# A change to a kernel

A Trainium2 kernel in raw Bass. Each change is traced through the code before it is run; then its result is given, and at the end why.

## The inputs

From the reference program:

~~~python
kernel_name = 'mk_dlrm_tower_d1_rec_r8_418a2e'
~~~

The reference program's inputs, by name, type and shape:

~~~text
dense_ctx: float32 [2048, 16]
ids: int32 [2048, 32]
tbl_0: float32 [1000, 16]
tbl_1: float32 [125000, 16]
tbl_2: float32 [12500, 16]
tbl_3: float32 [1000, 16]
tbl_4: float32 [1000, 16]
tbl_5: float32 [1250, 16]
tbl_6: float32 [125000, 16]
tbl_7: float32 [125000, 16]
tbl_8: float32 [12500, 16]
tbl_9: float32 [1000, 16]
tbl_10: float32 [125000, 16]
tbl_11: float32 [12500, 16]
tbl_12: float32 [1250, 16]
tbl_13: float32 [12500, 16]
tbl_14: float32 [1250, 16]
tbl_15: float32 [125000, 16]
tbl_16: float32 [1250, 16]
tbl_17: float32 [12500, 16]
tbl_18: float32 [1000, 16]
tbl_19: float32 [1250, 16]
tbl_20: float32 [1000, 16]
tbl_21: float32 [1000, 16]
tbl_22: float32 [12500, 16]
tbl_23: float32 [125000, 16]
tbl_24: float32 [12500, 16]
tbl_25: float32 [12500, 16]
tbl_26: float32 [125000, 16]
tbl_27: float32 [1000, 16]
tbl_28: float32 [12500, 16]
tbl_29: float32 [1250, 16]
tbl_30: float32 [1000, 16]
tbl_31: float32 [1250, 16]
W_top1: float32 [208, 512]
b_top1: float32 [512]
W_top2: float32 [512, 256]
b_top2: float32 [256]
W_top3: float32 [256, 1]
L0_rec_W0: float32 [32, 32, 64]
L0_rec_W1: float32 [32, 64, 64]
L0_rec_W2: float32 [32, 64, 64]
~~~

## The kernel

This version passes the check below.

~~~python
from contextlib import ExitStack
import concourse.bass as bass
from concourse import mybir
import numpy as np
ALU = mybir.AluOpType
ACT = mybir.ActivationFunctionType
AX_X = mybir.AxisListType.X
F32 = mybir.dt.float32
I32 = mybir.dt.int32
P = 128
FIELDS = 32
DIM = 16
K = 64
BATCH = 2048
Q = P // FIELDS
SB = 64
STEPS = BATCH // SB
COLS = SB * DIM
BLK = COLS // 2
XI = COLS // Q // DIM
TILES = BATCH // P
C0 = 5
CP = C0 - 1
CL = FIELDS * K // P
NT = CL // 2
NA = CP
POOL_CHUNK = NT - 1
CD = CL - 1
RING = 10
SP_QUADS, ACT_QUADS = (0, 1), (2, 3)
H1, H2 = 512, 256
DENSE = 16
TOP = K + DENSE
GROUPS_L1 = [(0, 3), (3, 2), (5, 2), (8, 3), (11, 3), (14, 2)]
GROUPS_L2 = [(0, 2), (2, 3), (5, 2), (8, 3), (11, 1), (12, 2), (14, 2)]
GROUPS_LAST = [(0, 2), (2, 3), (5, 2), (8, 3), (11, 1), (12, 2), (14, 1), (15, 1)]
A_USED = CD - (NT - NA)
POOL_AFTER_L1, POOL_AFTER_L2 = 9, 11
POOL_AFTER_L1_OF_0, POOL_AFTER_L2_OF_0 = 5, 14
L0_AFTER = 3
L0_OF_1_AFTER = 10, 13
L0_OF_2_AFTER = 7
GATHERED_BEFORE, THEN = 44, 4
MLP1_AFTER, MLP2_AFTER, MLP3_AFTER = 5, 5, 13
BUSY_BEFORE, BUSY_BETWEEN, BUSY_BEHIND = 4, 9, 6
BUSY_AT_END = 4, 2, 1
LATE_MLP1_AFTER, LATE_MLP2_AFTER, LATE_MLP3_AFTER = 6, 12, 1
def gathers_before(s):
    return min(GATHERED_BEFORE + XI * s, XI * STEPS)
def stored(s):
    return 32 * (s + 3)
def l0_by_dve(s):
    return min(2 * CP * (s + 1), 5 * CP)
def l0_by_pool(s):
    return CP * (s - 1) - CP // 2
def dve_slot(c):
    return c if c < POOL_CHUNK else c - 1
def dve_from(s, layer):
    if layer == 1:
        return max(0, 2 * CD * s - CD)
    return min(2 * CD * (s + 1), 2 * CD * STEPS - CD)
def pool_from(s, layer):
    if layer == 1:
        return max(0, 2 * s - 1)
    return min(2 * s + 2, 2 * STEPS - 1)
def build_kernel(nc, ids, table, first_row, dense_t, w0_mh, w0_hm, w1, w2, w_top1, b_top1, w_top2,
                 b_top2, w_top3, scratch, y):
    with ExitStack() as ctx:
        def sb(name, shape, dt=F32):
            return ctx.enter_context(nc.sbuf_tensor(name, shape, dt))
        def psum(name, shape, dt=F32):
            return ctx.enter_context(nc.psum_tensor(name, shape, dt))
        def sem(name):
            return ctx.enter_context(nc.semaphore(name))
        ids_s = sb("ids_s", [P, STEPS * XI], I32)
        first_s = sb("first_s", [P, 1], I32)
        x_rows = sb("x_rows", [P, 2, XI * DIM])
        spread = sb("spread", [P, 3, NT, COLS])
        q_tile = sb("q_tile", [P, COLS])
        p_dve = sb("p_dve", [P, RING, COLS])
        p_pool = sb("p_pool", [P, COLS])
        x_s = sb("x_s", [P, 2, COLS])
        p_l0 = sb("p_l0", [P, C0, COLS])
        out_l = sb("out_l", [P, 3, BLK])
        z = sb("z", [P, 2, 3, 2, SB // 2])
        z_all = sb("z_all", [P, 2, P])
        h1 = sb("h1", [P, H1 // P, P])
        h2 = sb("h2", [P, H2 // P, P])
        y_row = sb("y_row", [1, P])
        w0_b = sb("w0_b", [P, CP, K])
        w0_s = sb("w0_s", [P, C0, K])
        w1_s = sb("w1_s", [P, CL, K])
        w2_s = sb("w2_s", [P, CL, K])
        wt1 = sb("wt1", [P, 2, H1])
        wt2 = sb("wt2", [P, H1 // P, H2])
        wt3 = sb("wt3", [P, H2 // P])
        bt1 = sb("bt1", [P, H1 // P])
        bt2 = sb("bt2", [P, H2 // P])
        acc0 = psum("acc0", [P, BLK])
        acc1 = [psum(f"acc1_{u}", [P, BLK]) for u in range(2)]
        acc2 = psum("acc2", [P, BLK])
        xa = psum("xa", [P, COLS])
        xb = psum("xb", [P, COLS])
        ids_loaded = sem("ids_loaded")
        ids_rest_loaded = sem("ids_rest_loaded")
        w_loaded = sem("w_loaded")
        ids_ready = sem("ids_ready")
        w0_ready = sem("w0_ready")
        gathered = [sem(f"gathered{u}") for u in range(2)]
        x_stored = sem("x_stored")
        q_loaded = sem("q_loaded")
        half_gathered = [[sem(f"half{b}_of_step{s}_gathered") for b in range(2)] for s in range(2)]
        half_q_loaded = [[sem(f"half{b}_of_step{s}_q_loaded") for b in range(2)] for s in range(2)]
        half_a_loaded = [[sem(f"half{b}_of_step{s}_a_loaded") for b in range(2)] for s in range(2)]
        a_loaded = [sem(f"a_loaded{u}") for u in range(3)]
        b_loaded = [sem(f"b_loaded{u}") for u in range(3)]
        l0_made = sem("l0_made")
        l0_made_by_dve = sem("l0_made_by_dve")
        squares_made = sem("squares_made")
        l0_used = sem("l0_used")
        dve_made = sem("dve_made")
        dve_used = sem("dve_used")
        pool_made = sem("pool_made")
        pool_used = sem("pool_used")
        x1s_ready = sem("x1s_ready")
        x2s_ready = sem("x2s_ready")
        x1a_ready = sem("x1a_ready")
        x1b_ready = sem("x1b_ready")
        x2a_ready = sem("x2a_ready")
        x2b_ready = sem("x2b_ready")
        out_ready = [sem(f"out{n}_ready") for n in range(3)]
        z_made = [sem(f"z{n}_made") for n in range(3)]
        z_moved = sem("z_moved")
        dense_loaded = sem("dense_loaded")
        mlp_made = sem("mlp_made")
        mlp_done = sem("mlp_done")
        y_stored = sem("y_stored")
        CONSTS = [
            (w0_s[:, 0:CP, :], w0_mh[0:CP * P].rearrange("(c p) k -> p c k", p=P)),
            (w0_b[:], w0_hm.rearrange("(c p) k -> p c k", p=P)),
            (w0_s[0:FIELDS, CP, :], w0_mh[CP * P:]),
            (w1_s[:], w1.rearrange("(c p) k -> p c k", p=P)),
            (w2_s[:], w2.rearrange("(c p) k -> p c k", p=P)),
            (wt2[:], w_top2.rearrange("(c p) n -> p c n", p=P)),
            (wt3[:], w_top3), (bt1[:], b_top1), (bt2[:], b_top2),
            (wt1[:, 0, :], w_top1[0:P]), (wt1[0:TOP, 1, :], w_top1[P:]),
        ]
        LOADED = 16 * len(CONSTS)
        FIRST_IDS = 2 * XI
        block = ctx.enter_context(nc.Block())
        def load_tiles_by(engine, s, first_tile, n, quads, signal):
            for q in quads:
                o = Q * first_tile + q + 1
                first = scratch[s, o:o + 1, :]
                src = bass.AP(first.tensor, first.offset, [[COLS, FIELDS], [Q * COLS, n], [1, COLS]])
                engine.dma_start(spread[q * FIELDS:(q + 1) * FIELDS, s % 3, first_tile:first_tile + n, :],
                                 src).then_inc(signal, 16)
        def load_half_by(engine, s, b, quads):
            cols = slice(b * BLK, (b + 1) * BLK)
            for q in quads:
                engine.dma_start(q_tile[q * FIELDS:(q + 1) * FIELDS, cols],
                                 scratch[s, 0:FIELDS, cols]).then_inc(half_q_loaded[s][b], 16)
            for i, n, signal in ((0, NA, half_a_loaded[s][0]),) if b == 0 else \
                    ((0, NA // 2, half_a_loaded[s][1]), (NA // 2, NA - NA // 2, a_loaded[s])):
                for q in quads:
                    o = Q * i + q + 1
                    first = scratch[s, o:o + 1, cols]
                    src = bass.AP(first.tensor, first.offset, [[COLS, FIELDS], [Q * COLS, n], [1, BLK]])
                    engine.dma_start(spread[q * FIELDS:(q + 1) * FIELDS, s, i:i + n, cols],
                                     src).then_inc(signal, 16)
        @block.sync
        def _(sp):
            def store_half(s, b):
                sp.wait_ge(half_gathered[s][b], 16 * XI // 2)
                n = XI // 2 * DIM
                for first in 0, FIELDS:
                    dst = scratch[s, first:first + FIELDS, b * BLK:(b + 1) * BLK].rearrange(
                        "m (j n) -> m j n", j=Q)
                    sp.dma_start(dst, x_rows[:, s, b * n:(b + 1) * n]).then_inc(x_stored, 16)
            def store_x(s):
                sp.wait_ge(gathered[s % 2], 16 * XI * (s // 2))
                for first in 0, FIELDS:
                    dst = scratch[s, first:first + FIELDS, :].rearrange("m (j n) -> (m j) n", j=Q)
                    sp.dma_start(dst, x_rows[:, s % 2, :]).then_inc(x_stored, 16)
            def load_half(s, b, quads):
                load_half_by(sp, s, b, quads)
            def load_a(s):
                if s >= 3:
                    sp.wait_ge(dve_made, dve_from(s - 3, 2) + A_USED)
                sp.wait_ge(x_stored, stored(s))
                load_tiles_by(sp, s, 0, NA, range(Q), a_loaded[s % 3])
            def load_b(s, quads):
                if s >= 3:
                    sp.wait_ge(dve_made, dve_from(s - 3, 2) + CD)
                    sp.wait_ge(pool_made, pool_from(s - 3, 2) + 1)
                load_tiles_by(sp, s, NA, NT - NA, quads, b_loaded[s % 3])
            def q_is_free(s):
                if s >= 1:
                    sp.wait_ge(l0_made_by_dve, l0_by_dve(s - 1))
                    sp.wait_ge(squares_made, 2 * s)
                if s >= 3:
                    sp.wait_ge(l0_made, l0_by_pool(s - 1))
            def load_q(s):
                q_is_free(s)
                for q in range(Q):
                    sp.dma_start(q_tile[q * FIELDS:(q + 1) * FIELDS, :],
                                 scratch[s, 0:FIELDS, :]).then_inc(q_loaded, 16)
            sp.dma_start(ids_s[:, 0:FIRST_IDS], ids[:, 0:FIRST_IDS]).then_inc(ids_loaded, 16)
            sp.dma_start(first_s[:], first_row).then_inc(ids_loaded, 16)
            sp.dma_start(ids_s[:, FIRST_IDS:], ids[:, FIRST_IDS:]).then_inc(ids_rest_loaded, 16)
            for dst, src in CONSTS:
                sp.dma_start(dst, src).then_inc(w_loaded, 16)
            for b in range(2):
                store_half(0, b)
                sp.wait_ge(x_stored, 32 * (b + 1))
                load_half(0, b, SP_QUADS)
            load_b(0, SP_QUADS)
            store_half(1, 0)
            sp.wait_ge(x_stored, 96)
            q_is_free(1)
            load_half(1, 0, range(Q))
            store_half(1, 1)
            sp.wait_ge(x_stored, 128)
            load_half(1, 1, SP_QUADS)
            load_b(1, SP_QUADS)
            store_x(2)
            sp.wait_ge(x_stored, stored(2))
            load_q(2)
            load_a(2)
            for s in range(2, STEPS):
                load_b(s, range(Q))
                if s + 1 < STEPS:
                    store_x(s + 1)
                    load_a(s + 1)
                    load_q(s + 1)
        @block.gpsimd
        def _(pool):
            def gather(n):
                s, i = divmod(n, XI)
                if n == 0:
                    pool.wait_ge(ids_ready, 1)
                if n == FIRST_IDS:
                    pool.wait_ge(ids_ready, 2)
                if i == 0 and s >= 2:
                    pool.wait_ge(x_stored, stored(s - 2) if s >= 4 else 64 * (s - 1))
                nc.gpsimd.indirect_dma_start(
                    out=x_rows[:, s % 2, i * DIM:(i + 1) * DIM], out_offset=None, in_=table,
                    in_offset=bass.IndirectOffsetOnAxis(ap=ids_s[:, n:n + 1], axis=0),
                ).then_inc(half_gathered[s][i * 2 // XI] if s < 2 else gathered[s % 2], 16)
            def first_layer_products(s):
                pool.wait_ge(q_loaded, 16 * Q * (s - 1))
                pool.wait_ge(a_loaded[s % 3], 16 * Q * (s // 3 + 1))
                pool.wait_ge(l0_used, 2 * s)
                q = q_tile[:].rearrange("p (o n) -> p o n", o=1).broadcast_to([P, 2, COLS])
                for c in (0, 2) if s > 2 else (2,):
                    nc.gpsimd.tensor_tensor(p_l0[:, c:c + 2, :], spread[:, s % 3, c:c + 2, :],
                                            q, ALU.mult).then_inc(l0_made, 2)
            def product(s, layer):
                n = pool_from(s, layer)
                pool.wait_ge(x1s_ready if layer == 1 else x2s_ready, s + 1)
                if layer == 1:
                    pool.wait_ge(b_loaded[s % 3], 16 * Q * (s // 3 + 1))
                if n > 0:
                    pool.wait_ge(pool_used, n)
                nc.gpsimd.tensor_tensor(p_pool[:], spread[:, s % 3, POOL_CHUNK, :], x_s[:, layer - 1, :],
                                        ALU.mult).then_inc(pool_made, 1)
            def gathers(first, end):
                for n in range(min(first, XI * STEPS), min(end, XI * STEPS)):
                    gather(n)
            gathers(0, 3 * XI)
            product(0, 1)
            product(1, 1)
            gathers(3 * XI, gathers_before(1))
            for s in range(1, STEPS):
                n = gathers_before(s)
                if s + 1 < STEPS:
                    first_layer_products(s + 1)
                if s > 1:
                    gathers(n, n + THEN)
                product(s - 1, 2)
                gathers(n + THEN if s > 1 else n, n + 2 * THEN if s > 1 else n + THEN)
                if s + 1 < STEPS:
                    product(s + 1, 1)
                gathers(n + 2 * THEN if s > 1 else n + THEN, n + XI)
            product(STEPS - 1, 2)
        @block.scalar
        def _(act):
            def relu_a(acc, signal, halves=range(2)):
                for b in halves:
                    for to in 0, K:
                        last = nc.scalar.activation(xa[to:to + K, b * BLK:(b + 1) * BLK],
                                                    acc[b * K:(b + 1) * K, :], ACT.Relu)
                if halves[-1] == 1:
                    last.then_inc(signal, 1)
            def relu_b(acc, signal):
                for b in range(2):
                    lo, hi = acc[b * K:b * K + FIELDS, :], acc[b * K + FIELDS:(b + 1) * K, :]
                    for q in range(Q):
                        last = nc.scalar.activation(
                            xb[q * FIELDS:(q + 1) * FIELDS, b * BLK:(b + 1) * BLK],
                            hi if q % 2 == 0 else lo, ACT.Relu)
                last.then_inc(signal, 1)
            def relu_s(acc, layer, signal):
                for b in range(2):
                    for to in 0, K:
                        last = nc.scalar.activation(x_s[to:to + K, layer - 1, b * BLK:(b + 1) * BLK],
                                                    acc[b * K:(b + 1) * K, :], ACT.Relu)
                last.then_inc(signal, 1)
            def squares(s):
                act.wait_ge(q_loaded, 16 * Q * (s - 1))
                act.wait_ge(l0_used, 2 * s)
                nc.scalar.activation(p_l0[0:FIELDS, CP, :], q_tile[0:FIELDS, :],
                                     ACT.Square).then_inc(squares_made, 2)
            def half_squares(s, b):
                act.wait_ge(half_q_loaded[s][b], 16 * Q)
                if s > 0:
                    act.wait_ge(l0_used, 2 * s)
                cols = slice(b * BLK, (b + 1) * BLK)
                nc.scalar.activation(p_l0[0:FIELDS, CP, cols], q_tile[0:FIELDS, cols],
                                     ACT.Square).then_inc(squares_made, 1)
            def x1_a(s):
                if s == 1:
                    act.wait_ge(dve_made, POOL_CHUNK)
                if s >= 2:
                    act.wait_ge(dve_made, dve_from(s - 2, 2) + POOL_CHUNK)
                if s < 2:
                    for b in range(2):
                        act.wait_ge(l0_used, 2 * s + b + 1)
                        relu_a(acc0, x1a_ready, [b])
                else:
                    act.wait_ge(l0_used, 2 * (s + 1))
                    relu_a(acc0, x1a_ready)
            def x1_s(s):
                if s > 0:
                    act.wait_ge(pool_made, pool_from(s - 1, 1) + 1)
                relu_s(acc0, 1, x1s_ready)
            def out_0(s):
                if s > 0:
                    act.wait_ge(z_made[0], s)
                nc.scalar.activation(out_l[:, 0, :], acc0[:], ACT.Relu).then_inc(out_ready[0], 1)
            def x1_b(s):
                if s == 1:
                    act.wait_ge(dve_made, CD)
                if s >= 2:
                    act.wait_ge(dve_made, dve_from(s - 2, 2) + CD)
                relu_b(acc0, x1b_ready)
            def x2_a(s):
                act.wait_ge(dve_used, dve_from(s, 1) + CD)
                if s == 0:
                    act.wait_ge(pool_used, 1)
                if s + 1 < STEPS:
                    act.wait_ge(dve_made, dve_from(s + 1, 1) + POOL_CHUNK)
                else:
                    act.wait_ge(dve_made, dve_from(s - 1, 2) + POOL_CHUNK)
                relu_a(acc1[s % 2], x2a_ready)
            def x2_b(s):
                if s + 1 < STEPS:
                    act.wait_ge(dve_made, dve_from(s + 1, 1) + CD)
                else:
                    act.wait_ge(dve_made, dve_from(s - 1, 2) + CD)
                relu_b(acc1[s % 2], x2b_ready)
            def x2_s(s):
                if s > 0:
                    act.wait_ge(pool_made, pool_from(s - 1, 2) + 1)
                relu_s(acc1[s % 2], 2, x2s_ready)
            def out_1(s):
                if s > 0:
                    act.wait_ge(z_made[1], s)
                nc.scalar.activation(out_l[:, 1, :], acc1[s % 2][:], ACT.Relu).then_inc(out_ready[1], 1)
            def out_2(s):
                act.wait_ge(dve_used, dve_from(s, 2) + CD)
                if s > 0:
                    act.wait_ge(z_made[2], s)
                nc.scalar.activation(out_l[:, 2, :], acc2[:], ACT.Relu).then_inc(out_ready[2], 1)
            def move_sums(t, to, k, n):
                to_cols = z_all[to:to + K, k, :].rearrange("p (u b i) -> p b u i", u=2, b=2)
                for b in range(2):
                    last = nc.scalar.activation(to_cols[:, b], z[b * K:(b + 1) * K, t % 2, n], ACT.Copy)
                return last
            def move_z01(t):
                act.wait_ge(z_made[0], 2 * (t + 1))
                move_sums(t, 0, 0, 0)
                act.wait_ge(z_made[1], 2 * (t + 1))
                move_sums(t, K, 0, 1)
            def move_z2(t):
                act.wait_ge(z_made[2], 2 * (t + 1))
                move_sums(t, 0, 1, 2).then_inc(z_moved, 1)
            def load_dense(t):
                act.dma_start(z_all[K:TOP, 1, :], dense_t[:, t * P:(t + 1) * P]).then_inc(dense_loaded, 16)
            def mlp1(t):
                act.wait_ge(mlp_made, 3 * t + 1)
                for n in range(H1 // P):
                    last = nc.scalar.activation(h1[:, n, :], acc0[:, n * P:(n + 1) * P], ACT.Relu,
                                                bias=bt1[:, n:n + 1])
                last.then_inc(mlp_done, 1)
                if t + 1 < TILES:
                    load_dense(t + 1)
            def mlp2(t):
                act.wait_ge(mlp_made, 3 * t + 2)
                for n in range(H2 // P):
                    last = nc.scalar.activation(h2[:, n, :], acc0[:, n * P:(n + 1) * P], ACT.Relu,
                                                bias=bt2[:, n:n + 1])
                last.then_inc(mlp_done, 1)
            def mlp3(t):
                act.wait_ge(mlp_made, 3 * t + 3)
                if t > 0:
                    act.wait_ge(y_stored, 16 * t)
                nc.scalar.activation(y_row[:], acc0[0:1, 0:P], ACT.Copy).then_inc(mlp_done, 1)
                act.wait_ge(mlp_done, 3 * t + 3)
                act.dma_start(y[:, t * P:(t + 1) * P], y_row[:]).then_inc(y_stored, 16)
            load_dense(0)
            for b in range(2):
                act.wait_ge(x_stored, 32 * (b + 1))
                load_half_by(act, 0, b, ACT_QUADS)
                if b == 1:
                    load_tiles_by(act, 0, NA, NT - NA, ACT_QUADS, b_loaded[0])
                half_squares(0, b)
            act.wait_ge(w_loaded, LOADED)
            x1_a(0)
            x1_s(0)
            out_0(0)
            for s in range(STEPS):
                t = s // 2 - 2
                even = s % 2 == 0
                x1_b(s)
                if s >= 2:
                    out_2(s - 2)
                if s >= 1:
                    x2_a(s - 1)
                if s == 0:
                    half_squares(1, 0)
                    act.wait_ge(x_stored, 128)
                    load_half_by(act, 1, 1, ACT_QUADS)
                    load_tiles_by(act, 1, NA, NT - NA, ACT_QUADS, b_loaded[1])
                    half_squares(1, 1)
                if s > 1 and s + 1 < STEPS:
                    squares(s + 1)
                if t >= 0 and even:
                    mlp1(t)
                if t >= 0 and not even:
                    mlp2(t)
                if s >= 1:
                    x2_b(s - 1)
                if s == STEPS - 1:
                    move_z01(TILES - 2)
                    move_z2(TILES - 2)
                if s == 1:
                    squares(2)
                if t >= 0 and not even:
                    mlp3(t)
                if s >= 1:
                    x2_s(s - 1)
                    out_1(s - 1)
                if s % 2 == 1 and 3 <= s < STEPS - 1:
                    move_z01(s // 2 - 1)
                    move_z2(s // 2 - 1)
                if s + 1 < STEPS:
                    x1_a(s + 1)
                    x1_s(s + 1)
                    out_0(s + 1)
            x2_a(STEPS - 1)
            mlp1(TILES - 2)
            mlp2(TILES - 2)
            x2_b(STEPS - 1)
            out_2(STEPS - 2)
            x2_s(STEPS - 1)
            out_1(STEPS - 1)
            mlp3(TILES - 2)
            move_z01(TILES - 1)
            out_2(STEPS - 1)
            move_z2(TILES - 1)
            mlp1(TILES - 1)
            mlp2(TILES - 1)
            mlp3(TILES - 1)
            act.wait_ge(y_stored, 16 * TILES)
        @block.vector
        def _(dve):
            def over(x, n):
                return x.rearrange("p (o n) -> p o n", o=1).broadcast_to([P, n, x.shape[1]])
            def products(s, layer, c, n):
                i = dve_from(s, layer) + dve_slot(c)
                if i + n > RING:
                    dve.wait_ge(dve_used, i + n - RING)
                to, tile = i % RING, c % NT
                x = xa if c < NT else xb
                nc.vector.tensor_tensor(p_dve[:, to:to + n, :], spread[:, s % 3, tile:tile + n, :],
                                        over(x[:], n), ALU.mult).then_inc(dve_made, n)
            def layer1(s, c, n):
                if c == 0:
                    dve.wait_ge(x1a_ready, s + 1)
                    dve.wait_ge(a_loaded[s % 3], 16 * Q * (s // 3 + 1))
                if c <= NA < c + n:
                    dve.wait_ge(b_loaded[s % 3], 16 * Q * (s // 3 + 1))
                if c == NT:
                    dve.wait_ge(x1b_ready, s + 1)
                products(s, 1, c, n)
            def layer2(s, c, n):
                if c == 0:
                    dve.wait_ge(x2a_ready, s + 1)
                if c == NT:
                    dve.wait_ge(x2b_ready, s + 1)
                products(s, 2, c, n)
            def sums(s, n):
                if s % 2 == 0 and s >= 4:
                    dve.wait_ge(z_moved, s // 2 - 1)
                dve.wait_ge(out_ready[n], s + 1)
                nc.vector.reduce_sum(z[:, s // 2 % 2, n, s % 2, :],
                                     out_l[:, n, :].rearrange("p (i d) -> p i d", d=DIM),
                                     AX_X).then_inc(z_made[n], 1)
            def first_layer_half(s, b, first, n):
                dve.wait_ge(half_q_loaded[s][b], 16 * Q)
                if b == 0:
                    dve.wait_ge(half_a_loaded[s][0], 16 * Q)
                elif first == 0:
                    dve.wait_ge(half_a_loaded[s][1], 16 * Q)
                else:
                    dve.wait_ge(a_loaded[s], 16 * Q)
                if s > 0:
                    dve.wait_ge(l0_used, 2 * s)
                cols = slice(b * BLK, (b + 1) * BLK)
                nc.vector.tensor_tensor(p_l0[:, first:first + n, cols], spread[:, s, first:first + n, cols],
                                        over(q_tile[:, cols], n), ALU.mult).then_inc(l0_made_by_dve, n)
            def first_layer_of_2():
                dve.wait_ge(q_loaded, 16 * Q)
                dve.wait_ge(a_loaded[2], 16 * Q)
                dve.wait_ge(l0_used, 4)
                n = CP // 2
                nc.vector.tensor_tensor(p_l0[:, 0:n, :], spread[:, 2, 0:n, :],
                                        over(q_tile[:], n), ALU.mult).then_inc(l0_made_by_dve, 2 * n)
            dve.wait_ge(ids_loaded, 32)
            nc.vector.tensor_tensor(ids_s[:, 0:FIRST_IDS], ids_s[:, 0:FIRST_IDS],
                                    first_s[:].broadcast_to([P, FIRST_IDS]), ALU.add).then_inc(ids_ready, 1)
            dve.wait_ge(ids_rest_loaded, 16)
            nc.vector.tensor_tensor(ids_s[:, FIRST_IDS:], ids_s[:, FIRST_IDS:],
                                    first_s[:].broadcast_to([P, STEPS * XI - FIRST_IDS]),
                                    ALU.add).then_inc(ids_ready, 1)
            dve.wait_ge(w_loaded, LOADED)
            for part in (w0_s[:, 0:CP - 1, :], w0_b[:, 0:CP - 1, :]), \
                    (w0_s[0:K, CP - 1, :], w0_b[0:K, CP - 1, :]), \
                    (w0_s[K:P - FIELDS, CP - 1, :], w0_b[K:P - FIELDS, CP - 1, :]):
                nc.vector.tensor_tensor(part[0], part[0], part[1], ALU.add).then_inc(w0_ready, 1)
            first_layer_half(0, 0, 0, CP)
            first_layer_half(0, 1, 0, CP // 2)
            first_layer_half(0, 1, CP // 2, CP // 2)
            for s in range(STEPS):
                for c, n in GROUPS_L1:
                    if c == NT:
                        sums(s, 0)
                        if s >= 2:
                            sums(s - 2, 1)
                    if s == 0 and c == L0_OF_1_AFTER[0] + 1:
                        first_layer_half(1, 0, 0, CP)
                    if s == 0 and c == L0_OF_1_AFTER[1] + 1:
                        first_layer_half(1, 1, 0, CP // 2)
                        first_layer_half(1, 1, CP // 2, CP // 2)
                    layer1(s, c, n)
                if s >= 2:
                    sums(s - 2, 2)
                if s >= 1:
                    for c, n in GROUPS_L2:
                        if s == 1 and c == L0_OF_2_AFTER + 1:
                            first_layer_of_2()
                        layer2(s - 1, c, n)
            for c, n in GROUPS_LAST:
                if c == NT:
                    sums(STEPS - 2, 1)
                    sums(STEPS - 2, 2)
                if c == CL - 2:
                    sums(STEPS - 1, 1)
                layer2(STEPS - 1, c, n)
            sums(STEPS - 1, 2)
        @block.tensor
        def _(pe):
            def contract(acc, w, prod, start, stop):
                for b in range(2):
                    last = nc.tensor.matmul(acc[b * K:(b + 1) * K, :], w,
                                            prod[:, b * BLK:(b + 1) * BLK], start=start, stop=stop)
                return last
            def layer0(s, mlp_evictions):
                if mlp_evictions > 0:
                    pe.wait_ge(mlp_done, mlp_evictions)
                pe.wait_ge(x1b_ready, s)
                pe.wait_ge(out_ready[0], s)
                for c in CP, *range(CP):
                    rows = P if c < CP else FIELDS
                    if c == CP:
                        pe.wait_ge(squares_made, 2 * (s + 1))
                    elif s == 2 and c < CP // 2:
                        pe.wait_ge(l0_made_by_dve, l0_by_dve(2))
                    else:
                        pe.wait_ge(l0_made, l0_by_pool(s) - CP + c + 1)
                    last = contract(acc0, w0_s[0:rows, c, :], p_l0[0:rows, c, :], c == CP, c == CP - 1)
                last.then_inc(l0_used, 2)
            def layer0_half(s, b):
                if s > 0 and b == 0:
                    pe.wait_ge(x1b_ready, s)
                    pe.wait_ge(out_ready[0], s)
                for c in CP, *range(CP):
                    rows = P if c < CP else FIELDS
                    if c == CP:
                        pe.wait_ge(squares_made, 2 * s + b + 1)
                    else:
                        pe.wait_ge(l0_made_by_dve, 2 * CP * s + CP * b + c + 1)
                    last = nc.tensor.matmul(acc0[b * K:(b + 1) * K, :], w0_s[0:rows, c, :],
                                            p_l0[0:rows, c, b * BLK:(b + 1) * BLK],
                                            start=c == CP, stop=c == CP - 1)
                last.then_inc(l0_used, 1)
            def keep_busy(acc, n):
                for _ in range(n):
                    nc.tensor.matmul(acc[0:K, :], w1_s[:, 0, :],
                                     wt2[:, 0:BLK // H2, :].rearrange("p k n -> p (k n)"), start=True, stop=True)
            def pool_chunk(s, stop):
                pe.wait_ge(pool_made, pool_from(s, 1) + 1)
                contract(acc1[s % 2], w1_s[:, POOL_CHUNK, :], p_pool[:], False, stop
                         ).then_inc(pool_used, 1)
            def layer1(s, c):
                if c == 0 and s >= 2:
                    pe.wait_ge(out_ready[1], s - 1)
                if c != POOL_CHUNK:
                    i = dve_from(s, 1) + dve_slot(c)
                    pe.wait_ge(dve_made, i + 1)
                    contract(acc1[s % 2], w1_s[:, c, :], p_dve[:, i % RING, :], c == 0,
                             c == CL - 1 and s > 0).then_inc(dve_used, 1)
                if s == 1 and c == POOL_AFTER_L1_OF_0:
                    pool_chunk(0, True)
                if s > 0 and c == POOL_AFTER_L1:
                    pool_chunk(s, False)
            def layer2(s, c):
                if c == 0 and s > 0:
                    pe.wait_ge(out_ready[2], s)
                if c != POOL_CHUNK:
                    i = dve_from(s, 2) + dve_slot(c)
                    pe.wait_ge(dve_made, i + 1)
                    contract(acc2, w2_s[:, c, :], p_dve[:, i % RING, :], c == 0, c == CL - 1
                             ).then_inc(dve_used, 1)
                if c == (POOL_AFTER_L2 if s > 0 else POOL_AFTER_L2_OF_0):
                    pe.wait_ge(pool_made, pool_from(s, 2) + 1)
                    contract(acc2, w2_s[:, POOL_CHUNK, :], p_pool[:], False, False
                             ).then_inc(pool_used, 1)
            def mlp1(t):
                pe.wait_ge(z_moved, t + 1)
                pe.wait_ge(dense_loaded, 16 * (t + 1))
                pe.wait_ge(x1b_ready, min(2 * t + 5, STEPS))
                pe.wait_ge(out_ready[0], min(2 * t + 5, STEPS))
                if t > 0:
                    pe.wait_ge(mlp_done, 3 * t)
                for n in range(H1 // P):
                    cols = slice(n * P, (n + 1) * P)
                    nc.tensor.matmul(acc0[:, cols], wt1[:, 0, cols], z_all[:, 0, :],
                                     start=True, stop=False)
                    last = nc.tensor.matmul(acc0[:, cols], wt1[0:TOP, 1, cols], z_all[0:TOP, 1, :],
                                            start=False, stop=True)
                last.then_inc(mlp_made, 1)
            def mlp2(t):
                pe.wait_ge(mlp_done, 3 * t + 1)
                pe.wait_ge(x1b_ready, min(2 * t + 6, STEPS))
                pe.wait_ge(out_ready[0], min(2 * t + 6, STEPS))
                for n in range(H2 // P):
                    cols = slice(n * P, (n + 1) * P)
                    for k in range(H1 // P):
                        last = nc.tensor.matmul(acc0[:, cols], wt2[:, k, cols], h1[:, k, :],
                                                start=(k == 0), stop=(k == H1 // P - 1))
                last.then_inc(mlp_made, 1)
            def mlp3(t):
                pe.wait_ge(mlp_done, 3 * t + 2)
                for k in range(H2 // P):
                    last = nc.tensor.matmul(acc0[0:1, 0:P], wt3[:, k:k + 1], h2[:, k, :],
                                            start=(k == 0), stop=(k == H2 // P - 1))
                last.then_inc(mlp_made, 1)
            pe.wait_ge(w_loaded, LOADED)
            pe.wait_ge(w0_ready, 3)
            keep_busy(acc2, BUSY_BEFORE)
            layer0_half(0, 0)
            keep_busy(acc2, BUSY_BETWEEN)
            layer0_half(0, 1)
            keep_busy(acc2, BUSY_BEHIND)
            for s in range(STEPS):
                t = s // 2 - 2
                even = s % 2 == 0
                for c in range(CL):
                    layer1(s, c)
                    if t >= 0 and even and c == MLP1_AFTER:
                        mlp1(t)
                    if t >= 0 and not even and c == MLP2_AFTER:
                        mlp2(t)
                    if t >= 0 and not even and c == MLP3_AFTER:
                        mlp3(t)
                    if s == 0 and c in L0_OF_1_AFTER:
                        layer0_half(1, L0_OF_1_AFTER.index(c))
                if s > 0:
                    for c in range(CL):
                        layer2(s - 1, c)
                        if c == (L0_AFTER if s > 1 else L0_OF_2_AFTER) and s + 1 < STEPS:
                            layer0(s + 1, 3 * t + (1 if even else 3))
                        if s + 1 == STEPS and c == LATE_MLP1_AFTER:
                            mlp1(TILES - 2)
                        if s + 1 == STEPS and c == LATE_MLP2_AFTER:
                            mlp2(TILES - 2)
            for c in range(CL):
                layer2(STEPS - 1, c)
                if c == LATE_MLP3_AFTER:
                    mlp3(TILES - 2)
            pe.wait_ge(out_ready[1], STEPS)
            keep_busy(acc1[0], BUSY_AT_END[0])
            mlp1(TILES - 1)
            keep_busy(acc1[0], BUSY_AT_END[1])
            mlp2(TILES - 1)
            keep_busy(acc1[0], BUSY_AT_END[2])
            mlp3(TILES - 1)
def pairs():
    delta, m = np.divmod(np.arange(CP * P), FIELDS)
    m = np.concatenate([m, np.arange(FIELDS)])
    return m, (m + np.concatenate([delta + 1, np.zeros(FIELDS, int)])) % FIELDS
def layer_rows():
    c, p = np.divmod(np.arange(CL * P), P)
    m = (p % FIELDS + Q * (c % NT) + p // FIELDS + 1) % FIELDS
    h = (p + FIELDS * (c // NT)) % K
    return m * K + h
def kernel(**inputs):
    import concourse.bacc as bacc
    from concourse.bass_utils import run_bass_kernel_spmd
    raw = {k: np.asarray(v) for k, v in inputs.items()}
    m, h = pairs()
    w0 = raw["L0_rec_W0"]
    tables = [raw[f"tbl_{f}"] for f in range(FIELDS)]
    starts = np.cumsum([0] + [len(t) for t in tables[:-1]]).astype(np.int32)
    ids = raw["ids"].reshape(STEPS, Q, XI, FIELDS).transpose(3, 1, 0, 2).reshape(P, STEPS, XI)
    ids_of_halves = raw["ids"][:2 * SB].reshape(2, 2, Q, XI // 2, FIELDS).transpose(4, 2, 0, 1, 3)
    arrays = dict(
        ids=np.concatenate([ids_of_halves.reshape(P, 2, XI), ids[:, 2:]], axis=1).reshape(P, STEPS * XI),
        table=np.concatenate(tables), first_row=np.repeat(starts, Q)[:, None],
        dense_t=raw["dense_ctx"].T, w0_mh=w0[m, h], w0_hm=w0[h, m][:CP * P],
        w1=raw["L0_rec_W1"].reshape(FIELDS * K, K)[layer_rows()],
        w2=raw["L0_rec_W2"].reshape(FIELDS * K, K)[layer_rows()],
        w_top1=raw["W_top1"], b_top1=raw["b_top1"].reshape(H1 // P, P).T,
        w_top2=raw["W_top2"], b_top2=raw["b_top2"].reshape(H2 // P, P).T,
        w_top3=raw["W_top3"].reshape(H2 // P, P).T,
    )
    arrays = {f"in_{k}": np.ascontiguousarray(v) for k, v in arrays.items()}
    nc = bacc.Bacc("TRN2", target_bir_lowering=False, num_devices=1)
    aps = {k[3:]: nc.dram_tensor(k, v.shape, mybir.dt.from_np(v.dtype), kind="ExternalInput").ap()
           for k, v in arrays.items()}
    y = nc.dram_tensor("y", (1, BATCH), F32, kind="ExternalOutput").ap()
    scratch = nc.dram_tensor("x0_of_steps", (STEPS, 2 * FIELDS, COLS), F32, kind="Internal").ap()
    build_kernel(nc, scratch=scratch, y=y, **aps)
    result = run_bass_kernel_spmd(nc, [arrays], core_ids=[0])
    return result.results[0]["y"].reshape(BATCH, 1)
~~~

## The check

Each version is built for the chip and then run in the instruction-level simulator with its race detector on. The run must end, and the outputs must be finite and agree with the reference within bounds. A version can fail by a data race, a semaphore race, a deadlock, NaN or inf, wrong values, a read of memory that it has not written, or a refusal by the build. The simulator fills memory that was never written with NaN and refuses most reads of bytes that still belong to an earlier tile. The race detector takes semaphore waits and drains, with what follows from them, as order. Queue order serves between TensorE's matmuls and transposes, except in the row-tile case below; on another engine it does not order a compute instruction's write after an earlier compute instruction's read, whatever the distance. It also counts as data races, when nothing orders them, two engines on one PSUM bank and 32-partition quadrant, reads included; two matmuls from different row tiles of one tiling mode into one bank and quadrant; and two Pool instructions in which different Q7 cores both read or both write the same 16 partitions, the cores being counted from each operand's start partition. A wait on an engine's compute instruction covers its earlier compute instructions. Most reads of SBUF or PSUM bytes last written under another tensor's name are refused, padding included.

## Change 1, to the kernel above

~~~diff
--- before.py
+++ after.py
@@ -28,6 +28,7 @@
 CD = CL - 1
 RING = 10
 SP_QUADS, ACT_QUADS = (0, 1), (2, 3)
+ALL_QUADS = 0, 2, 1, 3
 H1, H2 = 512, 256
 DENSE = 16
 TOP = K + DENSE
@@ -36,23 +37,29 @@
 GROUPS_LAST = [(0, 2), (2, 3), (5, 2), (8, 3), (11, 1), (12, 2), (14, 1), (15, 1)]
 A_USED = CD - (NT - NA)
 POOL_AFTER_L1, POOL_AFTER_L2 = 9, 11
-POOL_AFTER_L1_OF_0, POOL_AFTER_L2_OF_0 = 5, 14
+POOL_AFTER_L1_OF_0, POOL_AFTER_L2_OF_0 = 4, 14
 L0_AFTER = 3
 L0_OF_1_AFTER = 10, 13
 L0_OF_2_AFTER = 7
 GATHERED_BEFORE, THEN = 44, 4
 MLP1_AFTER, MLP2_AFTER, MLP3_AFTER = 5, 5, 13
-BUSY_BEFORE, BUSY_BETWEEN, BUSY_BEHIND = 4, 9, 6
-BUSY_AT_END = 4, 2, 1
-LATE_MLP1_AFTER, LATE_MLP2_AFTER, LATE_MLP3_AFTER = 6, 12, 1
+BUSY_BETWEEN, BUSY_BEHIND = 2, 4
+BUSY_AT_END = 2, 1
+LATE_MLP1_AFTER, LATE_MLP2_AFTER, LATE_MLP3_AFTER = 4, 15, 6
 def gathers_before(s):
     return min(GATHERED_BEFORE + XI * s, XI * STEPS)
+def sums_by_act(s):
+    return s % 2 == 1 and s >= 5
 def stored(s):
     return 32 * (s + 3)
 def l0_by_dve(s):
     return min(2 * CP * (s + 1), 5 * CP)
 def l0_by_pool(s):
     return CP * (s - 1) - CP // 2
+def of_block(x, b):
+    return x.rearrange("p (h b n) -> p b h n", h=2, b=2)[:, b]
+def halves(acc):
+    return acc.rearrange("p (h n) -> p h n", h=2)
 def dve_slot(c):
     return c if c < POOL_CHUNK else c - 1
 def dve_from(s, layer):
@@ -148,6 +155,13 @@
         LOADED = 16 * len(CONSTS)
         FIRST_IDS = 2 * XI
         block = ctx.enter_context(nc.Block())
+        def store_half_by(engine, s, b):
+            engine.wait_ge(half_gathered[s][b], 16 * XI // 2)
+            n = XI // 2 * DIM
+            for first in 0, FIELDS:
+                dst = scratch[s, first:first + FIELDS, b * BLK:(b + 1) * BLK].rearrange(
+                    "m (j n) -> m j n", j=Q)
+                engine.dma_start(dst, x_rows[:, s, b * n:(b + 1) * n]).then_inc(x_stored, 16)
         def load_tiles_by(engine, s, first_tile, n, quads, signal):
             for q in quads:
                 o = Q * first_tile + q + 1
@@ -170,13 +184,6 @@
                                      src).then_inc(signal, 16)
         @block.sync
         def _(sp):
-            def store_half(s, b):
-                sp.wait_ge(half_gathered[s][b], 16 * XI // 2)
-                n = XI // 2 * DIM
-                for first in 0, FIELDS:
-                    dst = scratch[s, first:first + FIELDS, b * BLK:(b + 1) * BLK].rearrange(
-                        "m (j n) -> m j n", j=Q)
-                    sp.dma_start(dst, x_rows[:, s, b * n:(b + 1) * n]).then_inc(x_stored, 16)
             def store_x(s):
                 sp.wait_ge(gathered[s % 2], 16 * XI * (s // 2))
                 for first in 0, FIELDS:
@@ -188,7 +195,7 @@
                 if s >= 3:
                     sp.wait_ge(dve_made, dve_from(s - 3, 2) + A_USED)
                 sp.wait_ge(x_stored, stored(s))
-                load_tiles_by(sp, s, 0, NA, range(Q), a_loaded[s % 3])
+                load_tiles_by(sp, s, 0, NA, ALL_QUADS, a_loaded[s % 3])
             def load_b(s, quads):
                 if s >= 3:
                     sp.wait_ge(dve_made, dve_from(s - 3, 2) + CD)
@@ -202,7 +209,7 @@
                     sp.wait_ge(l0_made, l0_by_pool(s - 1))
             def load_q(s):
                 q_is_free(s)
-                for q in range(Q):
+                for q in ALL_QUADS:
                     sp.dma_start(q_tile[q * FIELDS:(q + 1) * FIELDS, :],
                                  scratch[s, 0:FIELDS, :]).then_inc(q_loaded, 16)
             sp.dma_start(ids_s[:, 0:FIRST_IDS], ids[:, 0:FIRST_IDS]).then_inc(ids_loaded, 16)
@@ -211,15 +218,14 @@
             for dst, src in CONSTS:
                 sp.dma_start(dst, src).then_inc(w_loaded, 16)
             for b in range(2):
-                store_half(0, b)
+                store_half_by(sp, 0, b)
                 sp.wait_ge(x_stored, 32 * (b + 1))
                 load_half(0, b, SP_QUADS)
             load_b(0, SP_QUADS)
-            store_half(1, 0)
+            store_half_by(sp, 1, 0)
             sp.wait_ge(x_stored, 96)
             q_is_free(1)
-            load_half(1, 0, range(Q))
-            store_half(1, 1)
+            load_half(1, 0, ALL_QUADS)
             sp.wait_ge(x_stored, 128)
             load_half(1, 1, SP_QUADS)
             load_b(1, SP_QUADS)
@@ -228,7 +234,7 @@
             load_q(2)
             load_a(2)
             for s in range(2, STEPS):
-                load_b(s, range(Q))
+                load_b(s, ALL_QUADS)
                 if s + 1 < STEPS:
                     store_x(s + 1)
                     load_a(s + 1)
@@ -269,8 +275,9 @@
                     gather(n)
             gathers(0, 3 * XI)
             product(0, 1)
+            gathers(3 * XI, 3 * XI + THEN)
             product(1, 1)
-            gathers(3 * XI, gathers_before(1))
+            gathers(3 * XI + THEN, gathers_before(1))
             for s in range(1, STEPS):
                 n = gathers_before(s)
                 if s + 1 < STEPS:
@@ -285,26 +292,30 @@
             product(STEPS - 1, 2)
         @block.scalar
         def _(act):
-            def relu_a(acc, signal, halves=range(2)):
-                for b in halves:
+            def relu_a(acc, signal):
+                for b in range(2):
                     for to in 0, K:
-                        last = nc.scalar.activation(xa[to:to + K, b * BLK:(b + 1) * BLK],
-                                                    acc[b * K:(b + 1) * K, :], ACT.Relu)
-                if halves[-1] == 1:
-                    last.then_inc(signal, 1)
+                        last = nc.scalar.activation(of_block(xa[to:to + K, :], b),
+                                                    halves(acc[b * K:(b + 1) * K, :]), ACT.Relu)
+                last.then_inc(signal, 1)
+            def half_relu_a(acc, h):
+                for b in range(2):
+                    for to in 0, K:
+                        last = nc.scalar.activation(of_block(xa[to:to + K, :], b)[:, h],
+                                                    halves(acc[b * K:(b + 1) * K, :])[:, h], ACT.Relu)
+                return last
             def relu_b(acc, signal):
                 for b in range(2):
                     lo, hi = acc[b * K:b * K + FIELDS, :], acc[b * K + FIELDS:(b + 1) * K, :]
                     for q in range(Q):
-                        last = nc.scalar.activation(
-                            xb[q * FIELDS:(q + 1) * FIELDS, b * BLK:(b + 1) * BLK],
-                            hi if q % 2 == 0 else lo, ACT.Relu)
+                        last = nc.scalar.activation(of_block(xb[q * FIELDS:(q + 1) * FIELDS, :], b),
+                                                    halves(hi if q % 2 == 0 else lo), ACT.Relu)
                 last.then_inc(signal, 1)
             def relu_s(acc, layer, signal):
                 for b in range(2):
                     for to in 0, K:
-                        last = nc.scalar.activation(x_s[to:to + K, layer - 1, b * BLK:(b + 1) * BLK],
-                                                    acc[b * K:(b + 1) * K, :], ACT.Relu)
+                        last = nc.scalar.activation(of_block(x_s[to:to + K, layer - 1, :], b),
+                                                    halves(acc[b * K:(b + 1) * K, :]), ACT.Relu)
                 last.then_inc(signal, 1)
             def squares(s):
                 act.wait_ge(q_loaded, 16 * Q * (s - 1))
@@ -324,9 +335,10 @@
                 if s >= 2:
                     act.wait_ge(dve_made, dve_from(s - 2, 2) + POOL_CHUNK)
                 if s < 2:
-                    for b in range(2):
-                        act.wait_ge(l0_used, 2 * s + b + 1)
-                        relu_a(acc0, x1a_ready, [b])
+                    for h in range(2):
+                        act.wait_ge(l0_used, 2 * s + h + 1)
+                        last = half_relu_a(acc0, h)
+                    last.then_inc(x1a_ready, 1)
                 else:
                     act.wait_ge(l0_used, 2 * (s + 1))
                     relu_a(acc0, x1a_ready)
@@ -338,6 +350,14 @@
                 if s > 0:
                     act.wait_ge(z_made[0], s)
                 nc.scalar.activation(out_l[:, 0, :], acc0[:], ACT.Relu).then_inc(out_ready[0], 1)
+            def sums_0(s, part):
+                act.wait_ge(out_ready[0], s + 1)
+                for i in range(part * SB // 4, (part + 1) * SB // 4):
+                    cols = out_l[:, 0, i * DIM:(i + 1) * DIM]
+                    last = nc.scalar.activation(cols, cols, ACT.Relu,
+                                                accum_out=z[:, s // 2 % 2, 0, 1, i:i + 1])
+                if part == 1:
+                    last.then_inc(z_made[0], 1)
             def x1_b(s):
                 if s == 1:
                     act.wait_ge(dve_made, CD)
@@ -373,9 +393,11 @@
                     act.wait_ge(z_made[2], s)
                 nc.scalar.activation(out_l[:, 2, :], acc2[:], ACT.Relu).then_inc(out_ready[2], 1)
             def move_sums(t, to, k, n):
-                to_cols = z_all[to:to + K, k, :].rearrange("p (u b i) -> p b u i", u=2, b=2)
+                to_cols = z_all[to:to + K, k, :].rearrange("p (u h b i) -> p b u h i", u=2, h=2, b=2)
                 for b in range(2):
-                    last = nc.scalar.activation(to_cols[:, b], z[b * K:(b + 1) * K, t % 2, n], ACT.Copy)
+                    last = nc.scalar.activation(
+                        to_cols[:, b], z[b * K:(b + 1) * K, t % 2, n].rearrange("p u (h i) -> p u h i", h=2),
+                        ACT.Copy)
                 return last
             def move_z01(t):
                 act.wait_ge(z_made[0], 2 * (t + 1))
@@ -427,7 +449,10 @@
                     out_2(s - 2)
                 if s >= 1:
                     x2_a(s - 1)
+                if sums_by_act(s):
+                    sums_0(s, 0)
                 if s == 0:
+                    store_half_by(act, 1, 1)
                     half_squares(1, 0)
                     act.wait_ge(x_stored, 128)
                     load_half_by(act, 1, 1, ACT_QUADS)
@@ -439,11 +464,13 @@
                     mlp1(t)
                 if t >= 0 and not even:
                     mlp2(t)
-                if s >= 1:
-                    x2_b(s - 1)
+                if sums_by_act(s):
+                    sums_0(s, 1)
                 if s == STEPS - 1:
                     move_z01(TILES - 2)
                     move_z2(TILES - 2)
+                if s >= 1:
+                    x2_b(s - 1)
                 if s == 1:
                     squares(2)
                 if t >= 0 and not even:
@@ -460,9 +487,9 @@
                     out_0(s + 1)
             x2_a(STEPS - 1)
             mlp1(TILES - 2)
+            out_2(STEPS - 2)
+            x2_b(STEPS - 1)
             mlp2(TILES - 2)
-            x2_b(STEPS - 1)
-            out_2(STEPS - 2)
             x2_s(STEPS - 1)
             out_1(STEPS - 1)
             mlp3(TILES - 2)
@@ -545,7 +572,8 @@
             for s in range(STEPS):
                 for c, n in GROUPS_L1:
                     if c == NT:
-                        sums(s, 0)
+                        if not sums_by_act(s):
+                            sums(s, 0)
                         if s >= 2:
                             sums(s - 2, 1)
                     if s == 0 and c == L0_OF_1_AFTER[0] + 1:
@@ -573,8 +601,8 @@
         def _(pe):
             def contract(acc, w, prod, start, stop):
                 for b in range(2):
-                    last = nc.tensor.matmul(acc[b * K:(b + 1) * K, :], w,
-                                            prod[:, b * BLK:(b + 1) * BLK], start=start, stop=stop)
+                    last = nc.tensor.matmul(halves(acc[b * K:(b + 1) * K, :]), w, of_block(prod, b),
+                                            start=start, stop=stop)
                 return last
             def layer0(s, mlp_evictions):
                 if mlp_evictions > 0:
@@ -591,19 +619,20 @@
                         pe.wait_ge(l0_made, l0_by_pool(s) - CP + c + 1)
                     last = contract(acc0, w0_s[0:rows, c, :], p_l0[0:rows, c, :], c == CP, c == CP - 1)
                 last.then_inc(l0_used, 2)
-            def layer0_half(s, b):
-                if s > 0 and b == 0:
+            def layer0_half(s, h):
+                if s > 0 and h == 0:
                     pe.wait_ge(x1b_ready, s)
                     pe.wait_ge(out_ready[0], s)
                 for c in CP, *range(CP):
                     rows = P if c < CP else FIELDS
                     if c == CP:
-                        pe.wait_ge(squares_made, 2 * s + b + 1)
+                        pe.wait_ge(squares_made, 2 * s + h + 1)
                     else:
-                        pe.wait_ge(l0_made_by_dve, 2 * CP * s + CP * b + c + 1)
-                    last = nc.tensor.matmul(acc0[b * K:(b + 1) * K, :], w0_s[0:rows, c, :],
-                                            p_l0[0:rows, c, b * BLK:(b + 1) * BLK],
-                                            start=c == CP, stop=c == CP - 1)
+                        pe.wait_ge(l0_made_by_dve, 2 * CP * s + CP * h + c + 1)
+                    for b in range(2):
+                        last = nc.tensor.matmul(halves(acc0[b * K:(b + 1) * K, :])[:, h], w0_s[0:rows, c, :],
+                                                of_block(p_l0[0:rows, c, :], b)[:, h],
+                                                start=c == CP, stop=c == CP - 1)
                 last.then_inc(l0_used, 1)
             def keep_busy(acc, n):
                 for _ in range(n):
@@ -669,7 +698,6 @@
                 last.then_inc(mlp_made, 1)
             pe.wait_ge(w_loaded, LOADED)
             pe.wait_ge(w0_ready, 3)
-            keep_busy(acc2, BUSY_BEFORE)
             layer0_half(0, 0)
             keep_busy(acc2, BUSY_BETWEEN)
             layer0_half(0, 1)
@@ -705,7 +733,6 @@
             mlp1(TILES - 1)
             keep_busy(acc1[0], BUSY_AT_END[1])
             mlp2(TILES - 1)
-            keep_busy(acc1[0], BUSY_AT_END[2])
             mlp3(TILES - 1)
 def pairs():
     delta, m = np.divmod(np.arange(CP * P), FIELDS)
~~~

### Trace

1. The diff, hunk by hunk:
 - Constants: `ALL_QUADS = 0, 2, 1, 3`, `POOL_AFTER_L1_OF_0` 5 to 4, shorter busy counts, new late MLP places, `sums_by_act(s)` (odd s from 5).
 - `of_block` and `halves`: block b of 1024 columns becomes two 256-column pieces, at h*512 + b*256.
 - `store_half_by` takes an engine. Store (1,1) moves from SP to ACT and still increments `x_stored`.
 - Quad order changes in `load_a`, `load_q`, `load_b` and the load of half (1,0).
 - Pool issues 4 gathers between `product(0, 1)` and `product(1, 1)`.
 - ACT relus get 3-D views. `half_relu_a(acc0, h)` replaces the per-block relu. `sums_0` writes z and increments `z_made[0]`. `move_sums` views change. `x2_b`, `out_2` and the moves are reordered.
 - DVE skips `sums(s, 0)` where ACT does it.
 - PE: `contract` uses split views, `layer0_half` writes half the columns of both blocks, and some `keep_busy` calls go.

2. Layout. COLS = 1024 and BLK = 512. A column is sample*16 + d, so block b, half h holds samples h*32 + b*16 + i, with i in 0..15. The accumulator holds that at partitions b*64.., columns h*256... `out_l` sums therefore have index h*16 + i. `move_sums` views z_all as (u h b i), giving u*64 + h*32 + b*16 + i, and z as (h i). The samples match. A matmul output stays 2*256 = 512 fp32, one bank. The moving view is 2x256 with unit inner step. The relu output into `xa` covers a piece of each of its two banks, still within 64 partitions. Shapes agree.

3. `layer0_half` flags. For h = 0, c = CP, each b runs `start=True` on its own two quadrants. For h = 1, `start` clears the bits of the whole bank in those quadrants, columns 0:256 included. The Trainium skill's PSUM page says bits, not data, are cleared, and the h = 0 group has already finished, so its sums survive. Values close here.

4. Is the early read of half 0 still legal beside PE's work on half 1? ACT runs, for s = 0:
 `act.wait_ge(l0_used, 2 * s + h + 1)` then `half_relu_a(acc0, h)`.
 With h = 0 the wait is `l0_used` >= 1. The four activations then read `acc[b * K:(b + 1) * K, :]` for b = 0 and 1: partitions 0..127, columns 0:256 of acc0. `acc0` is [128, 512] fp32, 2 KiB, exactly one bank.
 PE runs `layer0_half(0, 0)`, increments `l0_used` to 1, runs `keep_busy(acc2, 2)`, then `layer0_half(0, 1)`. That writes partitions 0..127, columns 256:512 of the same bank, in all four quadrants.

5. Does a wait order the two? PE's waits in `layer0_half(0, 1)` are `squares_made` >= 2 and `l0_made_by_dve` >= 4 + c + 1, that is 5 to 8. `squares_made` reaches 2 in `half_squares(0, 1)`, which ACT issues before `x1_a(0)`; it covers nothing after it. The DVE products wait for `half_q_loaded`, `half_a_loaded` and `a_loaded[0]`, none of which comes from the relu. The clause `if s > 0 and h == 0` is skipped for s = 0 and for h = 1. From the other side, ACT waits only for `l0_used` 1, which covers PE's half 0. So ACT's h = 0 reads and PE's h = 1 writes are unordered in both directions.
 In the old code the half was a block: ACT read partitions 0..63 while PE wrote 64..127, different quadrants. Now all four quadrants are shared. The columns are disjoint, but the PSUM page says a different address in the same bank and quadrant still collides. The check counts this as a data race.

6. The same in s = 1: `x1_a(1)` waits for `l0_used` >= 3 and reads every quadrant, while `layer0_half(1, 1)` waits only for squares 4 and products 13 to 16. A second occurrence.

7. `x_stored`. SP stores (1,0), +32 from 64 to 96, and waits `x_stored` >= 96. ACT's `store_half_by(act, 1, 1)` waits only for `half_gathered[1][1]`, which Pool raises without waiting for SP's 96. Could the two +32 streams mix? ACT reaches the store after `x1_b(0)`, which rests on step 0 work only. Nothing puts SP's wait before ACT's increments, so 96 can be met partly by half 1's store. That is a semaphore race. It lies later, however: `x1_a(0)` must first see `l0_used` >= 2, so PE has finished half 1 and both parties of step 5 have run before ACT issues this store.

8. `sums_0`. For s = 5 it waits `out_ready[0]` >= 6, which covers `out_0(5)` and ACT's earlier instructions, including the move at s = 3 that read z slot 0 for t = 0. It writes slot 5//2 % 2 = 0, u = 1. The ranges 0:16 and 16:32 give all 32 sums. In-place Relu on relu output is value-neutral. `z_made[0]` now has two incrementers, ACT for odd s >= 5 and DVE for every other s. `out_0(s)` waits `z_made[0]` >= s, and the next sum waits for that `out_0`, so the increments are serial. This closes.

9. Late order. At s = 31 the moves precede `x2_b(30)`. `z_made[2]` >= 30 needs DVE's `sums(29, 2)`, which follows layer 1 of step 31 and does not need `x2_b(30)`; no cycle. PE `mlp1(14)` after chunk 4 waits for `z_moved` 15, which those moves provide. `mlp2(14)` after chunk 15 needs `mlp_done` 43; ACT's `mlp1(14)` follows `x2_a(31)`. `out_2(30)` needs layer 2 of step 30, which PE issues before `mlp2`. `mlp3(14)` after chunk 6 of the last layer needs ACT's `mlp2(14)`, ahead of `x2_s(31)`. No deadlock.

10. Remaining places. `ALL_QUADS` permutes DMAs whose readers wait for all four. The Pool's gathers 48 to 51 are step 3; n = 48 waits `x_stored` >= 64*(3-1) = 128, which SP and ACT reach without `product(1, 1)`: ACT's store needs gathers up to 31 only. `POOL_AFTER_L1_OF_0` 4 only moves an accumulate after the start at c = 0. `keep_busy(acc2, ...)` writes acc2 before layer 2 starts it afresh.

11. Weighing. The PSUM conflict on acc0 in step 0 has no ordering on any schedule and its two parties run before the ACT store behind the semaphore race of step 7. No build rule is broken by the operands traced. The forecast is a data race between `half_relu_a(acc0, 0)` and `layer0_half(0, 1)`, with the `x_stored` race second.

Verdict before the run: it fails with a data race (chance of passing: 5 in 100).

### Result

The version failed with a data race.

~~~text
PsumBankConflict: PSUM bank conflict (core 0): PE WRITE(acc0) and the earlier Activation READ(acc0) both use PSUM bank 0, partitions 0-31, and nothing orders them: the earlier instruction is Activation instruction #17 and engine PE is only synchronized with Activation instructions through #15.
Prior Instruction I-2732 : ACT Activation out=[dt.float32@xa_set+65536:[[1024, 64], [1, 256]]] in=[dt.float32@acc0_set:[[512, 64], [1, 256]], 0, 1, 0] func=ActivationFunctionType.Relu 
Current Instruction I-6474 :  PE Matmult wait:S[squares_made]>=2 out=[dt.float32@acc0_set+256:[[512, 64], [1, 256]]] in=[dt.float32@p_l0_set+4608:[[5120, 32], [1, 256]], dt.float32@w0_s_set+256:[[320, 32], [1, 64]]] start_tensor_calc=True stop_tensor_calc=False tile_size=(32, 64) tile_position=(0, 0) 
~~~

## Trying a fix

Steps 4 to 6 found this fault: Activation #17 is a `half_relu_a(acc0, 0)` read of `acc0`, and PE's I-6474, at `acc0_set+256` with `squares_made` >= 2, is `layer0_half(0, 1)`; `x1_a` must wait for both halves. Step 7's `x_stored` race is mended too, by a wait for 96.

~~~diff
--- before.py
+++ after.py
@@ -299,10 +299,4 @@
                                                     halves(acc[b * K:(b + 1) * K, :]), ACT.Relu)
                 last.then_inc(signal, 1)
-            def half_relu_a(acc, h):
-                for b in range(2):
-                    for to in 0, K:
-                        last = nc.scalar.activation(of_block(xa[to:to + K, :], b)[:, h],
-                                                    halves(acc[b * K:(b + 1) * K, :])[:, h], ACT.Relu)
-                return last
             def relu_b(acc, signal):
                 for b in range(2):
@@ -335,12 +329,6 @@
                 if s >= 2:
                     act.wait_ge(dve_made, dve_from(s - 2, 2) + POOL_CHUNK)
-                if s < 2:
-                    for h in range(2):
-                        act.wait_ge(l0_used, 2 * s + h + 1)
-                        last = half_relu_a(acc0, h)
-                    last.then_inc(x1a_ready, 1)
-                else:
-                    act.wait_ge(l0_used, 2 * (s + 1))
-                    relu_a(acc0, x1a_ready)
+                act.wait_ge(l0_used, 2 * (s + 1))
+                relu_a(acc0, x1a_ready)
             def x1_s(s):
                 if s > 0:
@@ -453,4 +441,5 @@
                     sums_0(s, 0)
                 if s == 0:
+                    act.wait_ge(x_stored, 96)
                     store_half_by(act, 1, 1)
                     half_squares(1, 0)
~~~

With `l0_used` at 2 or 4, both half products are complete before ACT reads `acc0`; PE's next write there waits for `x1b_ready` and `out_ready[0]`. The wait for 96 puts ACT's increments after those that SP's wait counts. SP reaches 96 from gathers issued before any Pool product, so no cycle appears. The remaining risk is a fault in later parts the first run never reached, such as `accum_out` in `sums_0` or the late order. Chance of passing: 82 in 100.

The patched version passed the check.

The run confirms the patched version in the simulator, not on a chip; neither repair was tested alone. The patch cures both faults and gives up the overlap of half 0's relu with half 1's matmuls in steps 0 and 1. "`x1_a` must wait for both halves" is too strong: a PE wait for ACT's half 0 reads, on a signal of its own before `layer0_half(s, 1)`, would order the pair too.

## Why change 1 failed

The Trainium skill's PSUM page decides it: engines collide by bank and 32-partition quadrant, at disjoint columns too. Before the change half b was block b, so ACT and PE kept to different quadrants. A chip is harmed when the accesses overlap, by PSUM_COLLISION and wrong read data; whether they do here is not run.

For `x_stored`, an uncounted increment is safe if ordered after the wait or after the increments it counted. When SP made both stores, queue order gave the first; ACT's wait for 96 gives the second.

The trace in hindsight. The forecast before the first run was right, and by the reported pair; steps 4 and 5 decided it. Step 6's second occurrence goes with the same repair, and was not run by itself. Step 7's `x_stored` race was not reached in the failing run; the patched version orders ACT's increments behind the 96, and no run shows that race being reported. The pass also bears out the closings of steps 2, 3, 8 and 9 in the simulator.

To carry over. When a change re-splits a PSUM accumulation from partition halves to column halves of one bank, check each early read of the finished half against the matmuls still to come: disjoint columns do not separate two engines in a shared quadrant, so a wait must. When a store moves to another engine, check which waits on its semaphore relied on the old engine's queue order to keep the store's increments behind them.
